# A change to a kernel

A Trainium2 kernel in raw Bass for eight cores. Each change is traced through the code before it is run; then its result is given, and at the end why.

## The inputs

The reference program's inputs, by name, type and shape, before any split over the cores:

~~~text
L0_attn_x: float32 [1, 8192, 2048]
L0_attn_Wq: float32 [2048, 2048]
L0_attn_Wk: float32 [512, 2048]
L0_attn_Wv: float32 [512, 2048]
L0_attn_Wo: float32 [2048, 2048]
L0_ffn_W_router: float32 [2048, 8]
L0_ffn_W_gate: float32 [2048, 5504]
L0_ffn_W_up: float32 [2048, 5504]
L0_ffn_W_down: float32 [5504, 2048]
L0_ffn_sA_gate: float32 [2048, 8]
L0_ffn_sB_gate: float32 [8, 5504]
L0_ffn_sA_up: float32 [2048, 8]
L0_ffn_sB_up: float32 [8, 5504]
L0_ffn_sA_down: float32 [5504, 8]
L0_ffn_sB_down: float32 [8, 2048]
L0_ffn_A_gate: float32 [8, 2048, 8]
L0_ffn_B_gate: float32 [8, 8, 5504]
L0_ffn_A_up: float32 [8, 2048, 8]
L0_ffn_B_up: float32 [8, 8, 5504]
L0_ffn_A_down: float32 [8, 5504, 8]
L0_ffn_B_down: float32 [8, 8, 2048]
L0_ffn_expert_bias: float32 [8]
~~~

## The kernel

This version passes the check below. Parts that the changes do not touch are left out, as marked.

~~~python
import numpy as np
import ml_dtypes
from contextlib import ExitStack
import concourse.bass as bass
import concourse.mybir as mybir
from concourse.bass_utils import run_bass_kernel_spmd
F32 = mybir.dt.float32
BF16 = mybir.dt.bfloat16
AF = mybir.ActivationFunctionType
ALU = mybir.AluOpType
AX = mybir.AxisListType
BF = ml_dtypes.bfloat16
D = 2048
NT = 8192
NCORE = 8
TPC = NT // NCORE
NMY = TPC // 128
NALL = NT // 128
NH = 16
NKV = 4
HD = 128
KV = 512
DFF = 5504
NDFF = DFF // 128
NCB = D // 128
# ... lines 26 to 31 left out
C_QBIAS = 2
C_VNEPS = 4
RMS_EPS = float(np.finfo(np.float32).eps)
class Tally:
    def __init__(self):
        self.n = 0
    def up(self):
        self.n += 1
        return 1
# ... lines 41 to 48 stand in the diff
    wu_r = nc.dram_tensor("wu_r", [NDFF, 128, D], F32, kind="ExternalInput").ap()
    wd = nc.dram_tensor("wd", [DFF, D], F32, kind="ExternalInput").ap()
    rup = nc.dram_tensor("rup", [D, 152], F32, kind="ExternalInput").ap()
# ... lines 52 to 55 left out
    ebias = nc.dram_tensor("ebias", [128, 8], F32, kind="ExternalInput").ap()
    eye = nc.dram_tensor("eye", [128, 128], BF16, kind="ExternalInput").ap()
    ones = nc.dram_tensor("ones", [128, 128], BF16, kind="ExternalInput").ap()
# ... lines 59 to 67 stand in the diff
    def sem(name):
        return ctx.enter_context(nc.semaphore(name))
# ... lines 70 to 86 stand in the diff
    ln1 = [at(CONST0 + 1568 + 32 * i, f"ln1_{i}", [128, 8], F32) for i in range(2)]
    ln2 = [at(CONST0 + 1632 + 32 * i, f"ln2_{i}", [128, 8], F32) for i in range(2)]
# ... lines 89 to 108 stand in the diff
    vnT_sb = at(R0 + 53248, "vnT_sb", [128, NKV * TPC], BF16)
    dsum_sb = at(R0 + 61440, "dsum_sb", [32, 512], F32)
    rdn_sb = at(R0 + 63488, "rdn_sb", [128, 512], F32)
# ... lines 112 to 141 left out
    WDQ = [R0 + 24576, R0 + 28672] + [R0 + 4096 * i for i in range(6)] + [L0 + 4096 * i for i in range(5)]
    wdq_sb = [at(a, f"wdq_sb{i}", [128, 4 * 512], BF16) for i, a in enumerate(WDQ)]
    ffn_sb = xn2T
# ... lines 145 to 161 stand in the diff
    yT_ps = ps(bC, "yT_ps", [128, 512], F32)
    dn_ps = ps(bC, "dn_ps", [128, 512], F32)
    bC.close()
# ... lines 165 to 174 left out
    t2_ps = ps(d1P, "t2_ps", [72, TPC], F32)
    d1P.close()
    d2P = ExitStack()
# ... lines 178 to 199 stand in the diff
    y_done, yraw_done = sem("y_done"), sem("yraw_done")
    dsum_done, ydiv_done, yv_done = sem("dsum_done"), sem("ydiv_done"), sem("yv_done")
    dot_done, dot_read, corr_done = sem("dot_done"), sem("dot_read"), sem("corr_done")
# ... lines 203 to 216 left out
    d_var, d_neg, d_rstd, out_done, out_stored = sem("d_var"), sem("d_neg"), sem("d_rstd"), sem("out_done"), sem("out_stored")
    dve_seq = sem("dve_seq")
    act_seq = sem("act_seq")
# ... lines 220 to 225 stand in the diff
    SLOT, SLOT_BEFORE, DOT_SLOT, DOT_BEFORE = {}, {}, {}, {}
    holders = []
    for i in range(NGR + 2):
# ... lines 229 to 231 left out
        if i - 2 in DOT_AT:
            h = DOT_AT[i - 2]
            DOT_SLOT[h], DOT_BEFORE[h] = len(holders) % 3, holders[-3]
            holders.append(("dots", h))
    NCORR = NH + 1
# ... lines 237 to 261 stand in the diff
                s.wait_ge(dn_done, 16 * (h - 1))
            s.dma_start(out=qth[h % 2][:, :], in_=qtd[:, h * TPC:(h + 1) * TPC]).then_inc(qth_in[h % 2], 16)
        s.wait_ge(dn_done, 8 * 24)
        for t in range(2):
            s.dma_start(out=xa2[t][:, :], in_=x_my[t * 128:(t + 1) * 128, :]).then_inc(xr_in[t], 16)
# ... lines 267 to 279 left out
        for q in range(NMY):
            for hf in range(2):
                s.wait_ge(out_done, 2 * q + hf + 1)
                s.dma_start(out=out[q * 128:(q + 1) * 128, hf * 1024:(hf + 1) * 1024],
                            in_=x2r[q % 3][:, hf * 1024:(hf + 1) * 1024]).then_inc(out_stored, 16)
            if q + 3 < NMY:
                s.wait_ge(out_stored, 32 * (q + 1))
# ... lines 287 to 299 stand in the diff
                        in_=rows(woT)[:, cq * 4:(cq + 1) * 4, :]).then_inc(wo_in, 16)
        def gate_up(n):
            g.dma_start(out=cat(wg_sb[n % 4][:, :], NCB), in_=rows(wg_r[n])).then_inc(wgu_in[n % 4], 16)
            g.dma_start(out=cat(wu_sb[n % 4][:, :], NCB), in_=rows(wu_r[n])).then_inc(wgu_in[n % 4], 16)
        def down(n):
# ... lines 305 to 307 left out
            g.dma_start(out=cat(wdq_sb[n % 13][:, 0:nd * 512], nd),
                        in_=rows(wd[f0 * 128:(f0 + nd) * 128, j * 512:(j + 1) * 512])).then_inc(wd_in[n % 13], 16)
# ... lines 310 to 329 left out
        for n in range(13, NQ * NCH):
            g.wait_ge(dch_done, n - 12)
# ... lines 332 to 431 stand in the diff
            v.tensor_tensor(dv_sb[:, lo:hi], dots, vnT, ALU.mult).then_inc(dot_read, 1)
            v.wait_ge(dot_read, k)
            v.tensor_tensor(YT_sb[:, h * TPC + lo: h * TPC + hi], yTs_sb[:, lo:hi], dv_sb[:, lo:hi],
                            ALU.subtract).then_inc(corr_done, 1)
        for u in range(NU):
# ... lines 437 to 447 left out
            for j in range(1, 4):
                v.wait_ge(dve_seq, dv.n)
                add = v.tensor_tensor(dsum_sb[:, :], dn_ps[32 * j:32 * j + 32, :], dsum_sb[:, :], ALU.add)
# ... lines 451 to 539 left out
        for j in range(NQ):
            for q in range(NMY):
# ... lines 542 to 545 left out
                if j == NQ - 1:
# ... lines 547 to 552 left out
                    for hf in range(2):
                        x2 = x2r[q % 3][:, hf * 1024:(hf + 1) * 1024]
                        v.tensor_scalar(x2, x2, 1.0, ln3[b][:, 5:6], ALU.mult, ALU.add).then_inc(dve_seq, dv.up())
                        v.wait_ge(dve_seq, dv.n)
                        v.scalar_tensor_tensor(x2, ffn_sb[:, q * D + hf * 1024: q * D + (hf + 1) * 1024], ln3[b][:, 3:4],
                                               x2, ALU.mult, ALU.add).then_inc(out_done, 1)
    def scalar(a):
        ac = Tally()
        def rstd(dst, src, tmp, scale, eps):
            a.activation(tmp, src, AF.Ln, scale=scale, bias=eps).then_inc(act_seq, ac.up())
            a.wait_ge(act_seq, ac.n)
# ... lines 564 to 615 stand in the diff
                a.wait_ge(dn_done, (G - 8) // 4 + 1)
            a.activation(P_sb[G % 8][:, :], S_ps[SLOT[G]][:, :], AF.Exp).then_inc(e_done, 1)
        def router_exp(t):
# ... lines 619 to 621 left out
            a.activation(r_ex[t % 2][:, :], rps[:, 0:8], AF.Exp, scale=-1.0).then_inc(lex_done, 1)
        def factors_out(t):
            a.wait_ge(tgT_mm, t + 1)
            a.activation(cat(tgu_sb[:, :], 3)[:, :, t * 128:(t + 1) * 128], cat(tgT_ps, 3), AF.Copy).then_inc(tgT_done, 1)
# ... lines 626 to 629 left out
        for t in range(NMY):
# ... lines 631 to 648 left out
            for hf in range(2):
                a.activation(xn2b[:, hf * 1024:(hf + 1) * 1024], xa2[b][:, hf * 1024:(hf + 1) * 1024], AF.Identity,
                             scale=ln2[b][:, 3:4], bias=ln2[b][:, 5:6]).then_inc(xn2_done, 1)
# ... lines 652 to 667 left out
        for j in range(NQ):
            for q in range(NMY):
                a.wait_ge(q_done, j * NMY + q + 1)
                a.activation(ffn_sb[:, q * D + j * 512: q * D + (j + 1) * 512], ops[q][:, :], AF.Copy).then_inc(ffn_done, 1)
                if j == NQ - 1:
# ... lines 673 to 676 left out
                    rstd(ln3[b][:, 3:4], ln3[b][:, 1:2], ln3[b][:, 2:3], 1.0, ln_eps).then_inc(act_seq, ac.up())
                    a.wait_ge(d_neg, q + 1)
                    a.wait_ge(act_seq, ac.n)
# ... lines 680 to 763 stand in the diff
                h, qb = divmod(u, 2)
# ... lines 765 to 770 stand in the diff
                                   qth[h % 2][:, qb * 512:(qb + 1) * 512], start=True, stop=True)
                mm.then_inc(s_done, 1)
            if i >= 2:
                G = i - 2
                u, g = divmod(G, NG)
                kvh = u // (2 * NKV)
# ... lines 777 to 782 stand in the diff
                                   P_sb[G % 8][:, j * 512:(j + 1) * 512], start=(kt == 0), stop=(kt == NALL - 1))
                if g == NG - 1:
                    mm.then_inc(y_done, 1)
                if g % 4 == 3:
                    if g == 3 and u >= 1:
                        te.wait_ge(dsum_done, u)
                    for k in range(8):
                        c = 32 * (k % 4)
                        mm = te.matmul(dn_ps[c:c + 32, :], ones_sb[:, 0:32],
                                       P_sb[(G - 3 + k // 2) % 8][:, (k % 2) * 512:(k % 2 + 1) * 512],
                                       start=(g == 3 and k < 4), stop=(g == NG - 1 and k >= 4), tile_position=(0, c))
                    mm.then_inc(dn_done, 1)
                if G in DOT_AT:
# ... lines 796 to 798 left out
                    for half in range(2 if h < NH - 1 else 1):
                        mm = te.matmul(S_ps[DOT_SLOT[h]][:, half * 512:(half + 1) * 512], ones_sb[:, :],
                                       yv_sb[:, half * 512:(half + 1) * 512], start=True, stop=True)
                    mm.then_inc(dot_done, 1)
        def x2_transposes(t, r):
# ... lines 804 to 808 left out
            for j in range(8):
                c = r * 8 + j
                mm = te.transpose(ctp[:, j * 128:(j + 1) * 128], xn2b[:, c * 128:(c + 1) * 128], eye_sb[:, :])
            mm.then_inc(x2tp_done, 1)
        def router_mm(t):
# ... lines 814 to 817 left out
            for cb in range(NCB):
                mm = te.matmul(rps[:, :], xn2T[:, cb * TPC + t * 128: cb * TPC + (t + 1) * 128],
                               rup_sb[:, cb * 152:(cb + 1) * 152], start=(cb == 0), stop=(cb == NCB - 1))
            mm.then_inc(r_mm, 1)
        def factors_T(t):
# ... lines 823 to 825 left out
            for k in range(3):
                mm = te.transpose(tgT_ps[:, k * 128:(k + 1) * 128], tgu[t % 2][:, k * 72:(k + 1) * 72], eye_sb[:, :])
# ... lines 828 to 830 left out
        for t in range(NMY):
            for oc in range(4):
# ... lines 833 to 841 left out
                for cb in range(NCB):
                    mm = te.matmul(cps[f % 6][:, :], YT_sb[:, cb * TPC + t * 128: cb * TPC + (t + 1) * 128],
# ... lines 844 to 893 left out
        def down_mm(n, q):
            ch = n % NCH
            for dd in range(min(4, NDFF - ch * 4)):
                f = ch * 4 + dd
                mm = te.matmul(ops[q][:, :], hid[:, f * TPC + q * 128: f * TPC + (q + 1) * 128],
# ... lines 899 to 903 left out
        for j in range(NQ - 1):
            for ch in range(NCH):
                n = j * NCH + ch
                te.wait_ge(wd_in[n % 13], 16 * (n // 13 + 1))
                for q in range(NMY):
# ... lines 909 to 914 left out
                    mm = down_mm(n, q)
# ... lines 916 to 932 left out
        block.tensor(tensor)
    return nc
# ... lines 935 to 949 stand in the diff
                         np.asarray(I["L0_ffn_A_up"], f32).transpose(1, 0, 2).reshape(D, 64)], axis=1)
    rup = np.ascontiguousarray(np.concatenate([np.asarray(I["L0_ffn_W_router"], f32), ug, uu], axis=1))
# ... lines 952 to 959 left out
    ebias = np.ascontiguousarray(np.broadcast_to(np.asarray(I["L0_ffn_expert_bias"], f32).reshape(1, 8), (128, 8)))
    consts = np.zeros((128, 8), f32)
    consts[:, C_EPS_LN] = 1e-5
    consts[:, C_EPS_RMS] = RMS_EPS
# ... lines 964 to 970 stand in the diff
    in_maps = []
    for c in range(NCORE):
# ... lines 973 to 982 left out
~~~

## The check

Each version is built for the chip and then run in the instruction-level simulator with its race detector on. The run must end, and the outputs must be finite and agree with the reference within bounds. A version can fail by a data race, a semaphore race, a deadlock, NaN or inf, wrong values, a read of memory that it has not written, or a refusal by the build. The simulator fills memory that was never written with NaN and refuses most reads of bytes that still belong to an earlier tile.

## Change 1, to the kernel above

~~~diff
--- before.py
+++ after.py
@@ -41,8 +41,8 @@
 def build():
     nc = bass.Bass("TRN2", target_bir_lowering=False)
     x_my = nc.dram_tensor("x_my", [NT, D], F32, kind="ExternalInput").ap()
-    wqT = nc.dram_tensor("wqT", [D, D], F32, kind="ExternalInput").ap()
-    wkT = nc.dram_tensor("wkT", [D, KV], F32, kind="ExternalInput").ap()
+    wq_r = nc.dram_tensor("wq_r", [NH, 128, D], F32, kind="ExternalInput").ap()
+    wk_r = nc.dram_tensor("wk_r", [NKV, 128, D], F32, kind="ExternalInput").ap()
     wvT = nc.dram_tensor("wvT", [D, KV], F32, kind="ExternalInput").ap()
     woT = nc.dram_tensor("woT", [D, D], F32, kind="ExternalInput").ap()
     wg_r = nc.dram_tensor("wg_r", [NDFF, 128, D], F32, kind="ExternalInput").ap()
@@ -59,9 +59,7 @@
     consts = nc.dram_tensor("consts", [128, 8], F32, kind="ExternalInput").ap()
     out = nc.dram_tensor("out", [TPC, D], F32, kind="ExternalOutput").ap()
     qtd = nc.dram_tensor("qtd", [128, NH * TPC], BF16, kind="Internal").ap()
-    ktd = nc.dram_tensor("ktd", [128, NKV * TPC], BF16, kind="Internal").ap()
     vnd = nc.dram_tensor("vnd", [128, NKV * TPC], BF16, kind="Internal").ap()
-    vld = nc.dram_tensor("vld", [128, NMY * KV], BF16, kind="Internal").ap()
     ctx = ExitStack()
     def ps(st, name, shape, dt):
         return st.enter_context(nc.psum_tensor(name, shape, dt))
@@ -70,17 +68,15 @@
     def at(off, name, shape, dt):
         return nc.alloc_sbuf_tensor_at(name, shape, dt, offset=off)
     CONST0 = 16512
-    R0 = 18560
+    R0 = CONST0 + 1792
     KV0 = 98272
     UP0 = KV0 + 65536
     TOP0 = UP0 + 32768
     eye_sb = at(CONST0, "eye_sb", [128, 128], BF16)
     ones_sb = at(CONST0 + 288, "ones_sb", [128, 128], BF16)
     consts_sb = at(CONST0 + 1056, "consts_sb", [128, 8], F32)
-    st8 = [at(CONST0 + 1120 + 32 * i, f"st8_{i}", [128, 8], F32) for i in range(2)]
-    rv4 = at(CONST0 + 1184, "rv4", [128, 4], F32)
-    rk4 = [at(CONST0 + 1216 + 32 * i, f"rk4_{i}", [128, 4], F32) for i in range(2)]
-    rq16 = at(CONST0 + 1280, "rq16", [128, 16], F32)
+    lnA = [at(CONST0 + 1120 + 32 * i, f"lnA{i}", [128, 8], F32) for i in range(4)]
+    rv4 = [at(CONST0 + 1248 + 32 * i, f"rv4_{i}", [128, 4], F32) for i in range(2)]
     nshift = at(CONST0 + 1344, "nshift", [128, 8], F32)
     bst1 = at(CONST0 + 1376, "bst1", [128, 24], F32)
     bst2 = at(CONST0 + 1472, "bst2", [128, 24], F32)
@@ -89,20 +85,20 @@
     ln3 = [at(CONST0 + 1696 + 32 * i, f"ln3_{i}", [128, 8], F32) for i in range(2)]
     ebias_sb = at(CONST0 + 1760, "ebias_sb", [128, 8], F32)
     wv_sb = at(R0, "wv_sb", [128, NCB * KV], BF16)
-    wk_sb = at(R0 + 16384, "wk_sb", [128, NCB * KV], BF16)
-    xa = [at(R0 + 32768 + 8192 * i, f"xa{i}", [128, D], F32) for i in range(3)]
-    xn = [at(R0 + 57344 + 4096 * i, f"xn{i}", [128, D], BF16) for i in range(2)]
-    xnT = [at(R0 + 65536 + 4096 * i, f"xnT{i}", [128, D], BF16) for i in range(2)]
-    khat = [at(R0 + 73728 + 1024 * i, f"khat{i}", [128, KV], BF16) for i in range(2)]
-    wq_sb = at(KV0, "wq_sb", [128, NCB * D], BF16)
-    qtstage = at(KV0 + 65536, "qtstage", [128, NH * TPC], BF16)
-    qhat = at(KV0 + 98304, "qhat", [128, D], BF16)
-    ktl_sb = at(KV0 + 102400, "ktl_sb", [128, NKV * TPC], BF16)
-    vl_sb = at(KV0 + 110592, "vl_sb", [128, NMY * KV], BF16)
-    vnTl_sb = at(KV0 + 118784, "vnTl_sb", [128, NKV * TPC], BF16)
-    vnh = [at(KV0 + 126976 + 1024 * i, f"vnh{i}", [128, KV], BF16) for i in range(2)]
+    wk_sb = at(R0 + 16384, "wk_sb", [128, NKV * D], BF16)
+    xa = [at(R0 + 32768 + 8192 * i, f"xa{i}", [128, D], F32) for i in range(2)]
+    xn = [at(R0 + 49152 + 4096 * i, f"xn{i}", [128, D], BF16) for i in range(2)]
+    xnT_sb = at(R0 + 57344, "xnT_sb", [128, NCB * 512], BF16)
+    sq_sb = [at(R0 + 73728 + 1024 * i, f"sq_sb{i}", [128, 512], BF16) for i in range(2)]
+    qst = [at(R0 + 75776 + 1024 * i, f"qst{i}", [128, 512], BF16) for i in range(2)]
+    rr_sb = at(R0 + 77824, "rr_sb", [128, 512], F32)
     KV_sb = at(KV0, "KV_sb", [128, NKV * 2 * NT], BF16)
     KVh = KV_sb[:, :].rearrange("p (h w) -> p h w", h=NKV)
+    KVp = KV_sb[:, :].rearrange("p (k w) -> p k w", k=2 * NKV)
+    xown = lambda cb: KVp[:, cb // 4, 2048 + (cb % 4) * TPC: 2048 + (cb % 4 + 1) * TPC]
+    wqb = lambda h: KVp[:, h, 6144:8192] if h < 4 else KVp[:, 4 + (h - 4) // 3, 2048 * ((h - 4) % 3 + 1):2048 * ((h - 4) % 3 + 2)]
+    vnh = lambda t: KVp[:, t, 1024:1536]
+    vnT_own = KVp[:, :, 1536:2048]
     YT_sb = at(R0, "YT_sb", [128, NH * TPC], BF16)
     qth = [at(R0 + 32768 + 2048 * i, f"qth{i}", [128, TPC], BF16) for i in range(2)]
     P_sb = [at(R0 + 36864 + 2048 * i, f"P_sb{i}", [128, 1024], BF16) for i in range(8)]
@@ -145,17 +141,10 @@
     x2r = [at(a, f"x2r{i}", [128, D], F32) for i, a in enumerate((L0 + 28160, L0 + 36352, GAP0))]
     aC = ExitStack()
     tp_ps = [ps(aC, f"tp_ps{i}", [128, 1024], BF16) for i in range(2)]
-    a0w = ExitStack()
-    qps = ps(a0w, "qps", [128, D], F32)
-    vps = ps(a0w, "vps", [128, KV], F32)
-    kps = ps(a0w, "kps", [128, KV], F32)
-    a0w.close()
-    a1P = ExitStack()
-    kps2 = [ps(a1P, f"kps2_{i}", [128, KV], F32) for i in range(2)]
-    vps2 = [ps(a1P, f"vps2_{i}", [128, KV], F32) for i in range(2)]
-    ktp_ps = ps(a1P, "ktp_ps", [128, KV], BF16)
-    ksq_ps = ps(a1P, "ksq_ps", [128, KV], F32)
-    a1P.close()
+    kq_ps = [ps(aC, f"kq_ps{i}", [128, 512], F32) for i in range(3)]
+    ssq_ps = ps(aC, "ssq_ps", [128, 512], F32)
+    vnT_ps = ssq_ps[:, 0:256].bitcast(BF16)
+    v_ps = [ps(aC, f"v_ps{i}", [128, KV], F32) for i in range(2)]
     aC.close()
     bC = ExitStack()
     S_ps = [ps(bC, f"S_ps{i}", [128, 1024], F32) for i in range(3)]
@@ -178,22 +167,16 @@
     opb = [ps(d2P, f"opb{i}", [128, 512], F32) for i in range(NMY)]
     ops = [opb[i] for i in (6, 7, 2, 3, 0, 1, 4, 5)]
     consts_in = sem("consts_in")
-    x_in = [sem(f"x_in{i}") for i in range(3)]
-    wv_in, wq_in, wk_in = sem("wv_in"), sem("wq_in"), sem("wk_in")
-    ssq_done = sem("ssq_done")
-    var_done = sem("var_done")
-    rstd_done = sem("rstd_done")
-    xn_done = sem("xn_done")
-    xtr_done = sem("xtr_done")
-    xnT_done = sem("xnT_done")
-    qkv_done = sem("qkv_done")
-    qsq_done, qred_done = sem("qsq_done"), sem("qred_done")
-    ksq_done, kred_done = sem("ksq_done"), sem("kred_done")
-    vsq_done, vred_done = sem("vsq_done"), sem("vred_done")
-    krms_done, rms_done = sem("krms_done"), sem("rms_done")
-    hat_done = sem("hat_done")
-    hatT_ps_done, hatT_done = sem("hatT_ps_done"), sem("hatT_done")
-    own_stored, own_back = sem("own_stored"), sem("own_back")
+    x_in = [sem(f"x_in{i}") for i in range(2)]
+    wv_in, wk_in = [sem(f"wv_in{i}") for i in range(4)], sem("wk_in")
+    wq_in = [sem(f"wq_in{i}") for i in range(4)]
+    a_var, a_neg, xn_done = sem("a_var"), sem("a_neg"), sem("xn_done")
+    xtr_done, xnT_done = sem("xtr_done"), sem("xnT_done")
+    v_done, vev_done = sem("v_done"), sem("vev_done")
+    vsq_done, vred_done, rv_done, vnh_done, vnt_done = sem("vsq_done"), sem("vred_done"), sem("rv_done"), sem("vnh_done"), sem("vnt_done")
+    kq_done, sq_done, ssq_done, rr_done, ssq_free = sem("kq_done"), sem("sq_done"), sem("ssq_done"), sem("rr_done"), sem("ssq_free")
+    vn_stored = sem("vn_stored")
+    q_stored = [sem(f"q_stored{i}") for i in range(2)]
     qth_in = [sem("qth_in0"), sem("qth_in1")]
     vn_in = sem("vn_in")
     s_done, e_done, dn_done = sem("s_done"), sem("e_done"), sem("dn_done")
@@ -220,6 +203,21 @@
     SEQ = [(n, nh) for nh in range(2) for n in range(3)] + [(n, nh) for n in range(3, NDFF) for nh in range(2)]
     LAST = {n: max(s for s, k in enumerate(SEQ) if k[0] == n) for n in range(NDFF)}
     NS = len(SEQ)
+    NB = NALL // 4
+    JOBS = [("k", b, j) for b in range(4) for j in range(NKV)] + [("q", hf, h) for h in range(NH) for hf in range(2)] \
+        + [("k", b, j) for b in range(4, NB) for j in range(NKV)]
+    JOB = {k: i for i, k in enumerate(JOBS)}
+    Q0 = JOB["q", 0, 0]
+    USES = []
+    for b in range(NB):
+        if 1 <= b <= 2:
+            USES.append(("vn", 4 * b - 1))
+        if b < 2:
+            USES += [("vn", 4 * b + k) for k in range(3)]
+        USES += [("job", JOB["k", b, j]) for j in range(NKV)]
+        if b == 3:
+            USES += [("job", Q0 + k) for k in range(2 * NH)]
+    FREED = {k: i + 1 for i, k in enumerate(USES)}
     NGR = NU * NG
     DOT_AT = {(2 * h + 2) * NG + 16: h for h in range(NH - 1)}
     DOT_AT[(NU - 1) * NG + 16] = NH - 1
@@ -237,25 +235,26 @@
     cat = lambda ap, c: ap.rearrange("p (c o) -> p c o", c=c)
     rows = lambda ap: ap.rearrange("(c p) o -> p c o", p=128)
     def sync(s):
-        for t in range(NMY + 3):
-            if t >= 3:
-                s.wait_ge(xn_done, t - 2)
-            s.dma_start(out=xa[t % 3][:, :], in_=x_my[t * 128:(t + 1) * 128, :]).then_inc(x_in[t % 3], 16)
-        s.wait_ge(hatT_done, 4 * NMY)
-        s.dma_start(out=qtd[:, :], in_=qtstage[:, :]).then_inc(own_stored, 16)
-        s.dma_start(out=ktd, in_=ktl_sb[:, :]).then_inc(own_stored, 16)
-        s.dma_start(out=vld, in_=vl_sb[:, :]).then_inc(own_stored, 16)
-        s.dma_start(out=vnd, in_=vnTl_sb[:, :]).then_inc(own_stored, 16)
-        s.wait_ge(own_stored, 64)
-        s.dma_start(out=KVh[:, :, 0:TPC], in_=cat(ktd, NKV)).then_inc(own_back, 16)
-        for j in range(NKV):
-            s.dma_start(out=cat(KVh[:, j, NT:NT + TPC], NMY),
-                        in_=cat(vld, NMY)[:, :, j * 128:(j + 1) * 128]).then_inc(own_back, 16)
-        for t in range(NMY + 3, NALL):
-            s.wait_ge(xn_done, t - 2)
-            s.dma_start(out=xa[t % 3][:, :], in_=x_my[t * 128:(t + 1) * 128, :]).then_inc(x_in[t % 3], 16)
-        s.wait_ge(hatT_done, 4 * NMY + (NALL - NMY))
+        for t in range(NALL):
+            if t == 14:
+                s.wait_ge(ssq_free, FREED["vn", NMY - 1])
+                s.dma_start(out=cat(vnd, 2 * NKV), in_=vnT_own).then_inc(vn_stored, 16)
+            if t == 21:
+                for k in range(2 * NH):
+                    h, hf = divmod(k, 2)
+                    s.wait_ge(ssq_free, FREED["job", Q0 + k])
+                    s.dma_start(out=qtd[:, h * TPC + hf * 512: h * TPC + (hf + 1) * 512],
+                                in_=qst[k % 2][:, :]).then_inc(q_stored[k % 2], 16)
+            if t >= 2:
+                s.wait_ge(xn_done, t - 1)
+            s.dma_start(out=xa[t % 2][:, :], in_=x_my[t * 128:(t + 1) * 128, :]).then_inc(x_in[t % 2], 16)
+        for k in range(2):
+            s.wait_ge(q_stored[k], 16 * NH)
+        s.wait_ge(vn_stored, 16)
+        s.wait_ge(xn_done, NALL - 1)
         s.dma_start(out=qth[0][:, :], in_=qtd[:, 0:TPC]).then_inc(qth_in[0], 16)
+        s.wait_ge(v_done, NALL)
+        s.wait_ge(kq_done, len(JOBS))
         s.dma_start(out=vnT_sb[:, :], in_=vnd).then_inc(vn_in, 16)
         for h in range(1, NH):
             if h >= 2:
@@ -287,13 +286,12 @@
                 s.dma_start(out=x2r[q % 3][:, :], in_=out[(q + 3) * 128:(q + 4) * 128, :]).then_inc(x2_in[q % 3], 16)
         s.wait_ge(out_stored, 32 * NMY)
     def gpsimd(g):
-        g.dma_start(out=eye_sb[:, :], in_=eye).then_inc(consts_in, 16)
-        g.dma_start(out=ones_sb[:, :], in_=ones).then_inc(consts_in, 16)
-        g.dma_start(out=ebias_sb[:, :], in_=ebias).then_inc(consts_in, 16)
-        g.dma_start(out=consts_sb[:, :], in_=consts).then_inc(consts_in, 16)
-        g.dma_start(out=cat(wv_sb[:, :], NCB), in_=rows(wvT)).then_inc(wv_in, 16)
-        g.dma_start(out=cat(wq_sb[:, :], NCB), in_=rows(wqT)).then_inc(wq_in, 16)
-        g.dma_start(out=cat(wk_sb[:, :], NCB), in_=rows(wkT)).then_inc(wk_in, 16)
+        for c in range(4):
+            g.dma_start(out=cat(wv_sb[:, c * 4 * KV:(c + 1) * 4 * KV], 4), in_=rows(wvT)[:, 4 * c:4 * c + 4, :]).then_inc(wv_in[c], 16)
+        for j in range(NKV):
+            g.dma_start(out=wk_sb[:, j * D:(j + 1) * D], in_=wk_r[j]).then_inc(wk_in, 16)
+        for h in range(NH):
+            g.dma_start(out=wqb(h), in_=wq_r[h]).then_inc(wq_in[h // 4], 16)
         g.wait_ge(dn_done, 8 * 16)
         for cq in range(4):
             g.dma_start(out=cat(wo_sb[:, cq * 4 * D:(cq + 1) * 4 * D], 4),
@@ -332,100 +330,94 @@
             down(n)
     def vector(v):
         dv = Tally()
-        def moments(src, st, ssq, cnt):
-            v.wait_ge(ssq, cnt)
-            v.wait_ge(dve_seq, dv.n)
-            v.tensor_tensor(st[:, 2:3], st[:, 0:1], st[:, 0:1], ALU.mult).then_inc(dve_seq, dv.up())
-            v.wait_ge(dve_seq, dv.n)
-            return v.scalar_tensor_tensor(st[:, 2:3], st[:, 2:3], -1.0 / D, st[:, 1:2], ALU.mult, ALU.add)
-        def neg_mean_rstd(st):
-            v.tensor_tensor(st[:, 5:6], st[:, 0:1], st[:, 3:4], ALU.mult).then_inc(dve_seq, dv.up())
-            v.wait_ge(dve_seq, dv.n)
-            v.tensor_scalar(st[:, 5:6], st[:, 5:6], -1.0 / D, None, ALU.mult).then_inc(dve_seq, dv.up())
-            v.wait_ge(dve_seq, dv.n)
-        def a_sum(t):
-            v.wait_ge(x_in[t % 3], 16 * (t // 3 + 1))
-            v.tensor_reduce(st8[t % 2][:, 0:1], xa[t % 3][:, :], AX.X, ALU.add).then_inc(dve_seq, dv.up())
-            moments(xa[t % 3], st8[t % 2], ssq_done, t + 1).then_inc(var_done, 1)
-        def a_norm(t):
-            st = st8[t % 2]
-            v.wait_ge(rstd_done, t + 1)
-            if t >= 2:
-                v.wait_ge(xtr_done, 2 * (t - 1))
-            neg_mean_rstd(st)
-            v.tensor_scalar(xn[t % 2][:, :], xa[t % 3][:, :], st[:, 3:4], st[:, 5:6],
-                            ALU.mult, ALU.add).then_inc(xn_done, 1)
-        def a_xT(t, r):
-            v.wait_ge(xtr_done, 2 * t + r + 1)
-            if t >= 2:
-                v.wait_ge(qkv_done, t - 1)
-            v.tensor_copy(xnT[t % 2][:, r * 1024:(r + 1) * 1024], tp_ps[r][:, :]).then_inc(xnT_done, 1)
+        def x_stats(t):
+            if t >= NALL:
+                return
+            st = lnA[t % 4]
+            v.wait_ge(x_in[t % 2], 16 * (t // 2 + 1))
+            for k in range(4):
+                v.bn_stats(bst1[:, 6 * k:6 * k + 6], xa[t % 2][:, k * 512:(k + 1) * 512]).then_inc(dve_seq, dv.up())
+            v.wait_ge(dve_seq, dv.n)
+            v.bn_aggr(st[:, 0:2], bst1[:, :]).then_inc(a_var, 1)
+            v.wait_ge(a_var, t + 1)
+            v.tensor_scalar(st[:, 4:5], st[:, 0:1], -1.0, None, ALU.mult).then_inc(a_neg, 1)
+        def xT_out(t):
+            if t >= NALL:
+                return
+            b, k = divmod(t, 4)
+            for r in range(2):
+                v.wait_ge(xtr_done, 2 * t + r + 1)
+                if t < NMY:
+                    v.tensor_copy(KVp[:, 2 * r:2 * r + 2, 2048:6144].rearrange("p k (c q) -> p k c q", c=4)[:, :, :, t * 128:(t + 1) * 128],
+                                  tp_ps[r][:, :].rearrange("p (k c q) -> p k c q", k=2, c=4)).then_inc(xnT_done, 1)
+                    continue
+                if t >= NMY + 4:
+                    v.wait_ge(v_done, t - 3)
+                    v.wait_ge(kq_done, JOB["k", b - 1, NKV - 1] + 1)
+                v.tensor_copy(cat(xnT_sb[:, :], NCB)[:, 8 * r:8 * r + 8, k * 128:(k + 1) * 128],
+                              cat(tp_ps[r][:, :], 8)).then_inc(xnT_done, 1)
+        def scale(i):
+            kind, b, j = JOBS[i]
+            v.wait_ge(rr_done, i + 1)
+            if kind == "k":
+                if b == 3:
+                    v.wait_ge(vn_stored, 16)
+                dst = KVh[:, j, b * 512:(b + 1) * 512]
+            else:
+                k = i - Q0
+                if k >= 2:
+                    v.wait_ge(q_stored[k % 2], 16 * (k // 2))
+                dst = qst[k % 2][:, :]
+            v.tensor_tensor(dst, kq_ps[i % 3][:, :], rr_sb[:, :], ALU.mult).then_inc(ssq_free, 1)
+        def vn_scale(t):
+            v.wait_ge(vsq_done, t + 1)
+            v.tensor_reduce(rv4[t % 2][:, :], cat(qst[t % 2][:, :], NKV), AX.X, ALU.add).then_inc(vred_done, 1)
+            v.wait_ge(rv_done, t + 1)
+            r = rv4[t % 2][:, :].rearrange("p (h o) -> p h o", o=1).broadcast_to([128, NKV, 128])
+            v.tensor_tensor(cat(vnh(t), NKV), cat(v_ps[t % 2][:, :], NKV), r, ALU.mult).then_inc(vnh_done, 1)
+        def vnT_out(t):
+            v.wait_ge(vnt_done, t + 1)
+            dst = KVp[:, :, 1536:2048].rearrange("p (j b) q -> p j b q", b=2)[:, :, t // 4, (t % 4) * 128:(t % 4 + 1) * 128]
+            v.tensor_copy(dst, cat(vnT_ps, NKV)).then_inc(ssq_free, 1)
         v.wait_ge(consts_in, 64)
-        for t in range(NMY):
-            b = t % 2
-            a_sum(t)
-            a_norm(t)
-            for r in range(2):
-                a_xT(t, r)
-            v.wait_ge(qsq_done, t + 1)
-            v.tensor_reduce(rq16[:, :], qhat[:, :].rearrange("p (h d) -> p h d", h=16), AX.X, ALU.add).then_inc(qred_done, 1)
-            v.wait_ge(ksq_done, t + 1)
-            v.tensor_reduce(rk4[b][:, :], khat[b][:, :].rearrange("p (h d) -> p h d", h=4), AX.X, ALU.add).then_inc(kred_done, 1)
-            v.wait_ge(vsq_done, t + 1)
-            v.tensor_reduce(rv4[:, :], vl_sb[:, t * KV:(t + 1) * KV].rearrange("p (h d) -> p h d", h=4),
-                            AX.X, ALU.add).then_inc(vred_done, 1)
-            v.wait_ge(rms_done, t + 1)
-            for h in range(NH):
-                v.tensor_scalar(qhat[:, h * 128:(h + 1) * 128], qps[:, h * 128:(h + 1) * 128],
-                                rq16[:, h:h + 1], None, ALU.mult)
-            for j in range(NKV):
-                v.tensor_scalar(khat[b][:, j * 128:(j + 1) * 128], kps[:, j * 128:(j + 1) * 128],
-                                rk4[b][:, j:j + 1], None, ALU.mult)
-                v.tensor_scalar(vnh[b][:, j * 128:(j + 1) * 128],
-                                vps[:, j * 128:(j + 1) * 128], rv4[:, j:j + 1], None, ALU.mult)
-            v.tensor_copy(vl_sb[:, t * KV:(t + 1) * KV], vps[:, :]).then_inc(hat_done, 1)
-            for r in range(2):
-                v.wait_ge(hatT_ps_done, 4 * t + r + 1)
-                v.tensor_copy(qtstage[:, :].rearrange("p (h q) -> p h q", h=NH)[:, r * 8:(r + 1) * 8, t * 128:(t + 1) * 128],
-                              tp_ps[r][:, :].rearrange("p (j q) -> p j q", j=8)).then_inc(hatT_done, 1)
-            for r, dst in ((0, ktl_sb), (1, vnTl_sb)):
-                v.wait_ge(hatT_ps_done, 4 * t + 3 + r)
-                v.tensor_copy(cat(dst[:, :], NKV)[:, :, t * 128:(t + 1) * 128],
-                              cat(tp_ps[r][:, 0:KV], NKV)).then_inc(hatT_done, 1)
-        for i in range(NMY - 2, NALL + 3):
-            t = i + 2
-            if NMY <= t < NALL:
-                a_sum(t)
-            t = i + 1
-            if NMY <= t < NALL:
-                a_norm(t)
-            t = i
-            if NMY <= t < NALL:
-                for r in range(2):
-                    v.wait_ge(xtr_done, 2 * t + 2)
-                    v.wait_ge(qkv_done, t - 1)
-                    v.tensor_copy(xnT[t % 2][:, r * 1024:(r + 1) * 1024], tp_ps[r][:, :]).then_inc(xnT_done, 1)
-            t = i - 2
-            if NMY <= t < NALL:
-                b = t % 2
-                v.wait_ge(krms_done, t + 1)
-                if t >= NMY + 2:
-                    v.wait_ge(hatT_ps_done, 4 * NMY + t - 1 - NMY)
-                for j in range(NKV):
-                    v.tensor_scalar(khat[b][:, j * 128:(j + 1) * 128], kps2[b][:, j * 128:(j + 1) * 128],
-                                    rk4[b][:, j:j + 1], None, ALU.mult)
-                if t < NMY + 2:
-                    v.wait_ge(own_back, 80)
-                v.tensor_copy(KVh[:, :, NT + t * 128:NT + (t + 1) * 128], cat(vps2[b][:, :], NKV)).then_inc(hat_done, 1)
-            t = i - 3
-            if NMY <= t < NALL:
-                v.wait_ge(hatT_ps_done, 4 * NMY + t + 1 - NMY)
-                v.tensor_copy(KVh[:, :, t * 128:(t + 1) * 128], cat(ktp_ps[:, :], NKV)).then_inc(hatT_done, 1)
-            t = i - 1
-            if NMY <= t < NALL:
-                v.wait_ge(ksq_done, t + 1)
-                v.tensor_reduce(rk4[t % 2][:, :], ksq_ps[:, :].rearrange("p (h d) -> p h d", h=4),
-                                AX.X, ALU.add).then_inc(kred_done, 1)
+        x_stats(0)
+        x_stats(1)
+        xT_out(0)
+        x_stats(2)
+        x_stats(3)
+        for b in range(NB):
+            t = 4 * b
+            xT_out(t + 1)
+            if b >= 1:
+                scale(JOB["k", b, 0] - 1)
+            if 1 <= b <= 2:
+                vn_scale(t - 1)
+            x_stats(t + 4)
+            xT_out(t + 2)
+            if b < 2:
+                vn_scale(t)
+            if 1 <= b <= 2:
+                vnT_out(t - 1)
+            xT_out(t + 3)
+            if b < 2:
+                vn_scale(t + 1)
+                vnT_out(t)
+            x_stats(t + 5)
+            if b < 2:
+                vn_scale(t + 2)
+                vnT_out(t + 1)
+            x_stats(t + 6)
+            if b < 2:
+                vnT_out(t + 2)
+            scale(JOB["k", b, 0])
+            x_stats(t + 7)
+            scale(JOB["k", b, 1])
+            xT_out(t + 4)
+            scale(JOB["k", b, 2])
+            if b == 3:
+                for k in range(2 * NH):
+                    scale(Q0 + k - 1)
+        scale(len(JOBS) - 1)
         def correct(h, dots, lo, hi, k):
             vnT = vnT_sb[:, (h // NKV) * TPC + lo: (h // NKV) * TPC + hi]
             v.wait_ge(dot_done, k)
@@ -564,52 +556,86 @@
             return a.activation(dst, tmp, AF.Exp, scale=-0.5)
         ln_eps = consts_sb[:, C_EPS_LN:C_EPS_LN + 1]
         rms_eps = consts_sb[:, C_EPS_RMS:C_EPS_RMS + 1]
-        def a_ssq(t):
-            a.wait_ge(x_in[t % 3], 16 * (t // 3 + 1))
+        def x_norm(t):
+            if t >= NALL:
+                return
+            st = lnA[t % 4]
+            a.wait_ge(a_var, t + 1)
+            rstd(st[:, 3:4], st[:, 1:2], st[:, 2:3], 1.0, ln_eps).then_inc(act_seq, ac.up())
+            a.wait_ge(a_neg, t + 1)
+            a.wait_ge(act_seq, ac.n)
+            a.activation(st[:, 5:6], st[:, 4:5], AF.Copy, scale=st[:, 3:4]).then_inc(act_seq, ac.up())
+            a.wait_ge(act_seq, ac.n)
             if t >= 2:
                 a.wait_ge(xtr_done, 2 * (t - 1))
-            a.activation(xn[t % 2][:, :], xa[t % 3][:, :], AF.Square, accum_out=st8[t % 2][:, 1:2]).then_inc(ssq_done, 1)
-        def a_rstd(t):
-            st = st8[t % 2]
-            a.wait_ge(var_done, t + 1)
-            rstd(st[:, 3:4], st[:, 2:3], st[:, 4:5], 1.0 / D, ln_eps).then_inc(rstd_done, 1)
+            a.activation(xn[t % 2][:, :], xa[t % 2][:, :], AF.Identity, scale=st[:, 3:4], bias=st[:, 5:6]).then_inc(xn_done, 1)
+        def v_out(t):
+            a.wait_ge(v_done, t + 1)
+            if t < NMY:
+                a.activation(qst[t % 2][:, :], v_ps[t % 2][:, :], AF.Square).then_inc(vsq_done, 1)
+            elif t < NMY + 4:
+                a.wait_ge(vnt_done, NMY)
+            elif t < NMY + 8:
+                a.wait_ge(vn_stored, 16)
+            a.activation(KVh[:, :, NT + t * 128:NT + (t + 1) * 128], cat(v_ps[t % 2][:, :], NKV), AF.Copy).then_inc(vev_done, 1)
+        def v_norm(t):
+            a.wait_ge(vred_done, t + 1)
+            rstd(rv4[t % 2][:, :], rv4[t % 2][:, :], rv4[t % 2][:, :], 1.0, consts_sb[:, C_VNEPS:C_VNEPS + 1]).then_inc(rv_done, 1)
+        def square(i):
+            a.wait_ge(kq_done, i + 1)
+            if i >= 2:
+                a.wait_ge(ssq_done, i - 1)
+            a.activation(sq_sb[i % 2][:, :], kq_ps[i % 3][:, :], AF.Square).then_inc(sq_done, 1)
+        def root(i):
+            a.wait_ge(ssq_done, i + 1)
+            a.activation(ssq_ps[:, :], ssq_ps[:, :], AF.Ln, scale=1.0 / HD, bias=rms_eps).then_inc(act_seq, ac.up())
+            a.wait_ge(act_seq, ac.n)
+            if JOBS[i][0] == "q":
+                a.activation(rr_sb[:, :], ssq_ps[:, :], AF.Exp, scale=-0.5, bias=consts_sb[:, C_QBIAS:C_QBIAS + 1]).then_inc(rr_done, 1)
+            else:
+                a.activation(rr_sb[:, :], ssq_ps[:, :], AF.Exp, scale=-0.5).then_inc(rr_done, 1)
+        a.dma_start(out=consts_sb[:, :], in_=consts).then_inc(consts_in, 16)
+        a.dma_start(out=eye_sb[:, :], in_=eye).then_inc(consts_in, 16)
+        a.dma_start(out=ones_sb[:, :], in_=ones).then_inc(consts_in, 16)
+        a.dma_start(out=ebias_sb[:, :], in_=ebias).then_inc(consts_in, 16)
         a.wait_ge(consts_in, 64)
-        for t in range(NMY):
-            b = t % 2
-            a_ssq(t)
-            a_rstd(t)
-            a.wait_ge(qkv_done, t + 1)
-            if t >= 1:
-                a.wait_ge(hatT_ps_done, 4 * t - 2)
-            a.activation(qhat[:, :], qps[:, :], AF.Square).then_inc(qsq_done, 1)
-            a.wait_ge(qred_done, t + 1)
-            a.activation(rq16[:, :], rq16[:, :], AF.Ln, scale=1.0 / HD, bias=rms_eps).then_inc(act_seq, ac.up())
-            a.wait_ge(act_seq, ac.n)
-            a.activation(rq16[:, :], rq16[:, :], AF.Exp, scale=-0.5, bias=consts_sb[:, C_QBIAS:C_QBIAS + 1])
-            if t >= 2:
-                a.wait_ge(hatT_ps_done, 4 * (t - 1))
-            a.activation(khat[b][:, :], kps[:, :], AF.Square).then_inc(ksq_done, 1)
-            a.wait_ge(kred_done, t + 1)
-            rstd(rk4[b][:, :], rk4[b][:, :], rk4[b][:, :], 1.0 / HD, rms_eps).then_inc(krms_done, 1)
-            a.activation(vl_sb[:, t * KV:(t + 1) * KV], vps[:, :], AF.Square).then_inc(vsq_done, 1)
-            a.wait_ge(vred_done, t + 1)
-            rstd(rv4[:, :], rv4[:, :], rv4[:, :], 1.0, consts_sb[:, C_VNEPS:C_VNEPS + 1]).then_inc(rms_done, 1)
-        for i in range(NMY - 2, NALL + 3):
-            t = i - 2
-            if NMY <= t < NALL:
-                a.wait_ge(kred_done, t + 1)
-                rstd(rk4[t % 2][:, :], rk4[t % 2][:, :], rk4[t % 2][:, :], 1.0 / HD, rms_eps).then_inc(krms_done, 1)
-            t = i + 2
-            if NMY <= t < NALL:
-                a_ssq(t)
-            t = i + 1
-            if NMY <= t < NALL:
-                a_rstd(t)
-            t = i - 1
-            if NMY <= t < NALL:
-                a.wait_ge(qkv_done, t + 1)
-                a.wait_ge(kred_done, t)
-                a.activation(ksq_ps[:, :], kps2[t % 2][:, :], AF.Square).then_inc(ksq_done, 1)
+        x_norm(0)
+        x_norm(1)
+        x_norm(2)
+        for b in range(NB):
+            t = 4 * b
+            x_norm(t + 3)
+            if 1 <= b <= 2:
+                v_norm(t - 1)
+            v_out(t)
+            if b == 4:
+                root(JOB["k", b, 0] - 1)
+            x_norm(t + 4)
+            if b < 2:
+                v_norm(t)
+            v_out(t + 1)
+            x_norm(t + 5)
+            if b < 2:
+                v_norm(t + 1)
+            v_out(t + 2)
+            i = JOB["k", b, 0]
+            square(i)
+            if b < 2:
+                v_norm(t + 2)
+            square(i + 1)
+            root(i)
+            x_norm(t + 6)
+            square(i + 2)
+            root(i + 1)
+            square(i + 3)
+            root(i + 2)
+            v_out(t + 3)
+            root(i + 3)
+            if b == 3:
+                square(Q0)
+                for k in range(1, 2 * NH):
+                    square(Q0 + k)
+                    root(Q0 + k - 1)
         for G in range(NU * NG):
             a.wait_ge(s_done, G + 1)
             if G >= 8:
@@ -680,84 +706,101 @@
                     a.activation(ln3[b][:, 5:6], ln3[b][:, 4:5], AF.Identity, scale=ln3[b][:, 3:4],
                                  bias=nshift[:, q:q + 1]).then_inc(d_rstd, 1)
     def tensor(te):
-        te.wait_ge(consts_in, 64)
-        for t in range(NMY):
-            b = t % 2
+        def x_transposes(t):
+            if t >= NALL:
+                return
             te.wait_ge(xn_done, t + 1)
-            if t >= 1:
-                te.wait_ge(hatT_done, 4 * t)
             for r in range(2):
+                if t >= 1:
+                    te.wait_ge(xnT_done, 2 * (t - 1) + r + 1)
                 for j in range(8):
                     c = r * 8 + j
-                    mm = te.transpose(tp_ps[r][:, j * 128:(j + 1) * 128], xn[b][:, c * 128:(c + 1) * 128], eye_sb[:, :])
+                    mm = te.transpose(tp_ps[r][:, j * 128:(j + 1) * 128], xn[t % 2][:, c * 128:(c + 1) * 128], eye_sb[:, :])
                 mm.then_inc(xtr_done, 1)
-            te.wait_ge(xnT_done, 2 * t + 2)
-            if t == 0:
-                te.wait_ge(wq_in, 16)
-                te.wait_ge(wv_in, 16)
-                te.wait_ge(wk_in, 16)
-            else:
-                te.wait_ge(hat_done, t)
+        def v_mm(t):
+            if t >= 2:
+                te.wait_ge(vev_done, t - 1)
+            if 2 <= t < NMY + 2:
+                te.wait_ge(vnh_done, t - 1)
             for cb in range(NCB):
-                lhs = xnT[b][:, cb * 128:(cb + 1) * 128]
-                for oc in range(4):
-                    te.matmul(qps[:, oc * 512:(oc + 1) * 512], lhs, wq_sb[:, cb * D + oc * 512: cb * D + (oc + 1) * 512],
-                              start=(cb == 0), stop=(cb == NCB - 1))
-                te.matmul(vps[:, :], lhs, wv_sb[:, cb * KV:(cb + 1) * KV], start=(cb == 0), stop=(cb == NCB - 1))
-                mm = te.matmul(kps[:, :], lhs, wk_sb[:, cb * KV:(cb + 1) * KV], start=(cb == 0), stop=(cb == NCB - 1))
-            mm.then_inc(qkv_done, 1)
-            te.wait_ge(hat_done, t + 1)
-            for r in range(2):
-                for j in range(8):
-                    h = r * 8 + j
-                    mm = te.transpose(tp_ps[r][:, j * 128:(j + 1) * 128], qhat[:, h * 128:(h + 1) * 128], eye_sb[:, :])
-                mm.then_inc(hatT_ps_done, 1)
-            te.wait_ge(hatT_done, 4 * t + 1)
+                if cb % 8 == 0:
+                    te.wait_ge(xnT_done, 2 * t + cb // 8 + 1)
+                if t == 0 and cb % 4 == 0:
+                    te.wait_ge(wv_in[cb // 4], 16)
+                if t < NMY:
+                    lhs = xown(cb)[:, t * 128:(t + 1) * 128]
+                else:
+                    lhs = xnT_sb[:, cb * 512 + (t % 4) * 128: cb * 512 + (t % 4 + 1) * 128]
+                mm = te.matmul(v_ps[t % 2][:, :], lhs, wv_sb[:, cb * KV:(cb + 1) * KV], start=(cb == 0), stop=(cb == NCB - 1))
+            mm.then_inc(v_done, 1)
+        def vn_transposes(t):
+            te.wait_ge(vnh_done, t + 1)
+            if FREED["vn", t] >= 2:
+                te.wait_ge(ssq_free, FREED["vn", t] - 1)
             for j in range(NKV):
-                mm = te.transpose(tp_ps[0][:, j * 128:(j + 1) * 128], khat[b][:, j * 128:(j + 1) * 128], eye_sb[:, :])
-            mm.then_inc(hatT_ps_done, 1)
-            te.wait_ge(hatT_done, 4 * t + 2)
-            for j in range(NKV):
-                mm = te.transpose(tp_ps[1][:, j * 128:(j + 1) * 128], vnh[b][:, j * 128:(j + 1) * 128], eye_sb[:, :])
-            mm.then_inc(hatT_ps_done, 1)
-        for i in range(NMY - 2, NALL + 3):
-            t = i
-            if NMY <= t < NALL:
-                te.wait_ge(xn_done, t + 1)
-                te.wait_ge(xnT_done, 2 * t)
-                if t == NMY:
-                    te.wait_ge(hatT_done, 4 * NMY)
-                for r in range(2):
-                    for j in range(8):
-                        c = r * 8 + j
-                        mm = te.transpose(tp_ps[r][:, j * 128:(j + 1) * 128], xn[t % 2][:, c * 128:(c + 1) * 128], eye_sb[:, :])
-                    mm.then_inc(xtr_done, 1)
-            t = i - 3
-            if NMY <= t < NALL:
-                te.wait_ge(hat_done, t + 1)
-                if t > NMY:
-                    te.wait_ge(hatT_done, 4 * NMY + t - NMY)
-                for j in range(NKV):
-                    mm = te.transpose(ktp_ps[:, j * 128:(j + 1) * 128], khat[t % 2][:, j * 128:(j + 1) * 128], eye_sb[:, :])
-                mm.then_inc(hatT_ps_done, 1)
-            t = i - 1
-            if NMY <= t < NALL:
-                te.wait_ge(xnT_done, 2 * t + 2)
-                if t >= NMY + 2:
-                    te.wait_ge(ksq_done, t - 1)
-                    te.wait_ge(hat_done, t - 1)
-                for cb in range(NCB):
-                    lhs = xnT[t % 2][:, cb * 128:(cb + 1) * 128]
-                    te.matmul(kps2[t % 2][:, :], lhs, wk_sb[:, cb * KV:(cb + 1) * KV], start=(cb == 0), stop=(cb == NCB - 1))
-                    mm = te.matmul(vps2[t % 2][:, :], lhs, wv_sb[:, cb * KV:(cb + 1) * KV],
-                                   start=(cb == 0), stop=(cb == NCB - 1))
-                mm.then_inc(qkv_done, 1)
+                mm = te.transpose(vnT_ps[:, j * 128:(j + 1) * 128], vnh(t)[:, j * 128:(j + 1) * 128], eye_sb[:, :])
+            mm.then_inc(vnt_done, 1)
+        def job(i):
+            kind, b, j = JOBS[i]
+            if i >= 3:
+                te.wait_ge(ssq_free, FREED["job", i - 3])
+            if i == 0:
+                te.wait_ge(wk_in, 64)
+            if kind == "q" and b == 0 and j % 4 == 0:
+                te.wait_ge(wq_in[j // 4], 64)
+            if kind == "k":
+                te.wait_ge(xnT_done, 8 * (b + 1))
+            for cb in range(NCB):
+                if kind == "q":
+                    w, x = wqb(j)[:, cb * 128:(cb + 1) * 128], xown(cb)[:, b * 512:(b + 1) * 512]
+                else:
+                    w = wk_sb[:, j * D + cb * 128: j * D + (cb + 1) * 128]
+                    x = xown(cb)[:, b * 512:(b + 1) * 512] if b < 2 else xnT_sb[:, cb * 512:(cb + 1) * 512]
+                mm = te.matmul(kq_ps[i % 3][:, :], w, x, start=(cb == 0), stop=(cb == NCB - 1))
+            mm.then_inc(kq_done, 1)
+        def squares_sum(i):
+            te.wait_ge(sq_done, i + 1)
+            if FREED["job", i] >= 2:
+                te.wait_ge(ssq_free, FREED["job", i] - 1)
+            te.matmul(ssq_ps[:, :], ones_sb[:, :], sq_sb[i % 2][:, :], start=True, stop=True).then_inc(ssq_done, 1)
+        te.wait_ge(consts_in, 64)
+        x_transposes(0)
+        for b in range(NB):
+            t = 4 * b
+            i = JOB["k", b, 0]
+            x_transposes(t + 1)
+            v_mm(t)
+            if b == 4:
+                squares_sum(i - 1)
+            if 1 <= b <= 2:
+                vn_transposes(t - 1)
+            x_transposes(t + 2)
+            v_mm(t + 1)
+            if b < 2:
+                vn_transposes(t)
+            x_transposes(t + 3)
+            v_mm(t + 2)
+            if b < 2:
+                vn_transposes(t + 1)
+            job(i)
+            if b < 2:
+                vn_transposes(t + 2)
+            x_transposes(t + 4)
+            for k in range(1, NKV):
+                job(i + k)
+                squares_sum(i + k - 1)
+            v_mm(t + 3)
+            squares_sum(i + NKV - 1)
+            if b == 3:
+                job(Q0)
+                for k in range(1, 2 * NH):
+                    job(Q0 + k)
+                    squares_sum(Q0 + k - 1)
         def buffer_free(holder):
             if holder is not None and holder[0] == "scores":
                 te.wait_ge(e_done, holder[1] + 1)
             elif holder is not None:
                 te.wait_ge(dot_read, holder[1] + 1)
-        te.wait_ge(hatT_done, 4 * NMY + NALL - NMY)
         for i in range(NGR + 2):
             if i < NGR:
                 u, g = divmod(i, NG)
@@ -765,6 +808,10 @@
                 if qb == 0 and g == 0:
                     te.wait_ge(qth_in[h % 2], 16 * (h // 2 + 1))
                 buffer_free(SLOT_BEFORE[i])
+                if i == 0:
+                    te.wait_ge(xnT_done, 2 * NALL)
+                if 1 <= i <= 2:
+                    te.wait_ge(ssq_free, len(USES) - 2 + i)
                 for j in range(2):
                     kt = 2 * g + j
                     mm = te.matmul(S_ps[SLOT[i]][:, j * 512:(j + 1) * 512], KVh[:, h // NKV, kt * 128:(kt + 1) * 128],
@@ -777,6 +824,8 @@
                 te.wait_ge(e_done, G + 1)
                 if g == 0 and u >= 1:
                     te.wait_ge(yraw_done, u)
+                if G == 0:
+                    te.wait_ge(vev_done, NALL)
                 for j in range(2):
                     kt = 2 * g + j
                     mm = te.matmul(yT_ps[:, :], KVh[:, kvh, NT + kt * 128:NT + (kt + 1) * 128],
@@ -935,15 +984,16 @@
 def prep_inputs(I):
     f32 = np.float32
     x = np.ascontiguousarray(np.asarray(I["L0_attn_x"], dtype=f32).reshape(NT, D))
-    wqT = np.ascontiguousarray(np.asarray(I["L0_attn_Wq"], f32).T)
-    wkT = np.ascontiguousarray(np.asarray(I["L0_attn_Wk"], f32).T)
+    blocks = lambda w, n: np.ascontiguousarray(w.reshape(NCB, 128, n, 128).transpose(2, 1, 0, 3).reshape(n, 128, D))
+    wq_r = blocks(np.asarray(I["L0_attn_Wq"], f32).T, NH)
+    wk_r = blocks(np.asarray(I["L0_attn_Wk"], f32).T, NKV)
     wvT = np.ascontiguousarray(np.asarray(I["L0_attn_Wv"], f32).T)
     woT = np.ascontiguousarray(np.asarray(I["L0_attn_Wo"], f32).T)
     wg = np.asarray(I["L0_ffn_W_gate"], f32)
     wu = np.asarray(I["L0_ffn_W_up"], f32)
     wd = np.ascontiguousarray(np.asarray(I["L0_ffn_W_down"], f32))
-    wg_r = np.ascontiguousarray(wg.reshape(NCB, 128, NDFF, 128).transpose(2, 1, 0, 3).reshape(NDFF, 128, D))
-    wu_r = np.ascontiguousarray(wu.reshape(NCB, 128, NDFF, 128).transpose(2, 1, 0, 3).reshape(NDFF, 128, D))
+    wg_r = blocks(wg, NDFF)
+    wu_r = blocks(wu, NDFF)
     ug = np.concatenate([np.asarray(I["L0_ffn_sA_gate"], f32),
                          np.asarray(I["L0_ffn_A_gate"], f32).transpose(1, 0, 2).reshape(D, 64)], axis=1)
     uu = np.concatenate([np.asarray(I["L0_ffn_sA_up"], f32),
@@ -964,7 +1014,7 @@
     consts[:, C_QBIAS] = -0.5 * np.log(128.0)
     consts[:, C_VNEPS] = 1e-24
     common = dict(
-        wqT=wqT, wkT=wkT, wvT=wvT, woT=woT, wg_r=wg_r, wu_r=wu_r, wd=wd,
+        wq_r=wq_r, wk_r=wk_r, wvT=wvT, woT=woT, wg_r=wg_r, wu_r=wu_r, wd=wd,
         rup=rup, vbg=vbg, vbu=vbu, udn=udn, vbd=vbd, ebias=ebias,
         eye=np.eye(128, dtype=BF), ones=np.ones((128, 128), BF), consts=consts,
     )
~~~

### Trace

1. Hunks in order.
 - Inputs: `wqT`, `wkT` become `wq_r`, `wk_r`; `ktd`, `vld` go.
 - SBUF: `R0` = CONST0 + 1792; new `lnA`, `rv4`, two-slot `xa`, `xn`, `xnT_sb`, `sq_sb`, `qst`, `rr_sb`; own x, Wq, vn and vnT lie inside `KV_sb` through `KVp`.
 - PSUM: `tp_ps` x2, `kq_ps` x3, `ssq_ps` (aliased by `vnT_ps`), `v_ps` x2.
 - Semaphores replaced; `JOBS`, `USES`, `FREED` added.
 - sync: two-slot x loads, `vnd` store at t = 14, q stores at t = 21.
 - gpsimd: weights in pieces; the constants move to the scalar queue.
 - vector, scalar, tensor: phase A becomes a hand-interleaved schedule over 16 blocks.
 - Attention start: waits on `xnT_done`, `ssq_free`, `vev_done`.
 - Host: `blocks` repacks the weights.

2. SBUF bytes. `ebias_sb` ends at CONST0 + 1792 = 18304 = `R0`. `lnA` covers 1120 to 1248, `rv4` 1248 to 1296, below `nshift` at 1344. `rr_sb` ends at R0 + 79872 = 98176, under KV0 = 98272. `KV_sb` ends at 98272 + 131072 = 229344, under 229376. These fit. The addresses `L0` and `GAP0` are in left-out lines.

3. PSUM: 2 + 3 + 1 + 2 = 8 banks of 2 KiB. `vnT_ps` is 256 fp32 columns viewed as 512 bf16, 1 KiB inside one bank. All fits.

4. Does the overlay in `KVp` destroy live data? Each of the 8 rows has 8192 columns. K and V of the own tokens take columns 0 to 1023, `vnh` 1024 to 1535, `vnT_own` 1536 to 2047, x and Wq 2048 upward. V tiles 8 to 11 overwrite `vnh` after `a.wait_ge(vnt_done, NMY)`; tiles 12 to 15 after `vn_stored`; tile 16 needs `v_done` 17, and `v_mm(16)` is issued behind all 32 q jobs. The Trainium skill's TensorE page says matmuls complete in program order, so the q reads are over by then. K block 3 waits for `vn_stored`. The overlay holds.

5. Is `xnT_sb` overwritten early? `xT_out(12)` waits for `v_done` 9, which is `v_mm(8)`, and for `kq_done` at `JOB["k", 2, 3] + 1`, all four readers of block 2. Tile 63 has the same form. Closed by those two waits.

6. Can a DMA count be met by the wrong transfers? `x_in[t % 2]` has one load in flight, since `s.wait_ge(xn_done, t - 1)` precedes the next load into that slot. `wq_in` and `wk_in` are waited for at their full total of 64, and `wv_in` has one transfer per semaphore. `q_stored[k % 2]` is waited for at 16 * (k // 2) before that slot is refilled. None is ambiguous.

7. The schedule is interleaved by hand on in-order engines, so block b = 0 needs a run by hand. Vector: `x_stats(0)`, `x_stats(1)`, `xT_out(0)`, `x_stats(2)`, `x_stats(3)`, then `xT_out(1)`, `x_stats(4)`, `xT_out(2)`, `vn_scale(0)`, `xT_out(3)`, `vn_scale(1)`, `vnT_out(0)`, `x_stats(5)`. Scalar: `x_norm(0)` to `x_norm(3)`, `v_out(0)`, `x_norm(4)`, `v_norm(0)`, `v_out(1)`, `x_norm(5)`, `v_norm(1)`, `v_out(2)`. Tensor: transposes 0, 1, `v_mm(0)`, transposes 2, `v_mm(1)`, `vn_transposes(0)`, transposes 3, `v_mm(2)`.

8. First trips. `x_norm(2)` needs `a_var` 3 and `xtr_done` 2, both reached. `x_norm(3)` needs `a_var` 4 and `xtr_done` 4; transposes 1 need only `xn_done` 2 and `xnT_done` 2. `x_norm(4)` needs `a_var` 5, from `x_stats(4)`, and `xtr_done` 6, from transposes 2 after `v_mm(0)`. All arrive. `v_norm(0)` needs `vred_done` 1, which `vn_scale(0)` gives before it waits for `rv_done` 1. Tile 0 gets through; `vn_transposes(0)` has FREED 1 and needs no `ssq_free`.

9. Does tile 1 get through as well? `xT_out(3)` waits for transposes 3, which need `xn_done` 4 and `xnT_done` 6; both are reached. `vn_scale(1)` waits for `vsq_done` 2, from `v_out(1)`, reached. It issues the reduction (`vred_done` = 2) and stops at `v.wait_ge(rv_done, t + 1)`, value 2.

10. Who raises `rv_done` to 2? Only `v_norm(1)` on scalar, which stands behind `x_norm(t + 5)` = `x_norm(5)`. That begins with `a.wait_ge(a_var, t + 1)`, value 6. `a_var` is incremented only by `v.bn_aggr(...)` in `x_stats`, once per tile. Before `vn_scale(1)` vector has run `x_stats(0)` to `x_stats(4)`, so `a_var` stands at 5. The sixth increment is in `x_stats(5)`, behind `vn_scale(1)` and `vnT_out(0)` in vector's stream.

11. Could another path break the ring? No other engine increments `a_var` or `rv_done`, and `if t >= NALL: return` does not fire for t = 5. Scalar waits for `a_var` 6 at 5; vector waits for `rv_done` 2 at 1. A wait holds each stream, so timing cannot help. Tensor goes on to `vn_transposes(1)` and stops at `vnh_done` 2; sync stops at load 7, wanting `xn_done` 6 at 5.

12. Is anything met earlier? `bst1` is reused only after `v.wait_ge(a_var, t + 1)`. `qst[0]` is rewritten by `v_out(2)` only after `v_mm(2)`, which waits for `vnh_done` 1, so the reduction of tile 0 has read it. The first `kq_ps` use starts after `vn_transposes(1)` and is never reached. Operands look legal: copies of three free dimensions on vector, bf16 transposes into a bf16 view, fp32 writes by scalar into `ssq_ps`.

13. The attention start, for completeness: `xnT_done` 128 frees banks 0 and 1, `ssq_free` at len(USES) - 1 and len(USES) frees banks 2 to 5, `vev_done` 64 frees 6 and 7. These close, but stand after the stop.

14. Weighing: memory layout, counts and bank hand-over hold where printed. The one fault is the ring between vector at `vn_scale(1)` and scalar at `x_norm(5)`; it is certain on every schedule and falls in the first block. The forecast is a deadlock.

Verdict before the run: it deadlocks (chance of passing: 3 in 100).

### Result

The version deadlocked.

~~~text
DeadlockException: Deadlock detected!
simulate(): machine quiescent with 5 timeline(s) still parked — deadlock:
  Core 0: DVE waits for ACT, ACT waits for DVE.
  Core 0: DVE is stuck at I-773 (EventSemaphore, just before kernel.py:377): rv_done (Sem121) is 1 and must be >= 2. ACT I-3582 (Activation, kernel.py:556) would add 1, but comes 13 instructions after I-3569, where ACT is stuck; 6 more instructions would add to it.
  Core 0: ACT is stuck at I-3569 (EventSemaphore, just before kernel.py:554): a_var (Sem112) is 5 and must be >= 6. DVE I-783 (BNStatsAggregate, kernel.py:341) would add 1, but comes 10 instructions after I-773, where DVE is stuck; 58 more instructions would add to it.
  Core 0: PE is stuck at I-8689 (EventSemaphore, just before kernel.py:741): vnh_done (Sem122) is 1 and must be >= 2. DVE I-774 (TensorTensor, kernel.py:377) would add 1, but comes 1 instruction after I-773, where DVE is stuck; 6 more instructions would add to it.
  Core 0: SP is stuck at I-160 (EventSemaphore, just before kernel.py:250): xn_done (Sem114) is 5 and must be >= 6. ACT I-3578 (Activation, kernel.py:571) would add 1, but comes 9 instructions after I-3569, where ACT is stuck; 58 more instructions would add to it.
  Core 0: PL is stuck at I-489 (EventSemaphore, just before kernel.py:297): dn_done (Sem137) is 0 and must be >= 128. PE I-13062 (Matmult, kernel.py:840) would add 1, but comes 4373 instructions after I-8689, where PE is stuck; 255 more instructions would add to it.
~~~

## Trying a fix

Step 10 found this ring: DVE holds at `rv_done` 1 of 2, ACT at `a_var` 5 of 6. Scalar must issue `v_norm(t + 1)` before `x_norm(t + 5)`, matching vector's `vn_scale(t + 1)` before `x_stats(t + 5)`. The other three `v_norm` calls follow statistics that vector issues earlier.

~~~diff
--- before.py
+++ after.py
@@ -615,7 +615,7 @@
                 v_norm(t)
             v_out(t + 1)
-            x_norm(t + 5)
             if b < 2:
                 v_norm(t + 1)
+            x_norm(t + 5)
             v_out(t + 2)
             i = JOB["k", b, 0]
~~~

After `v_out(1)`, `v_norm(1)` needs only `vred_done` 2, which vector gives before its wait. Vector then reaches `x_stats(5)`, so `a_var` 6 arrives; b = 1 has the same order. No count or address changes. Traced by hand, the later blocks, the q jobs with `q_stored`, and the attention start close. A second fault may lie in code never reached, such as the overlay, numerical bounds or left-out lines, but none was found. Chance of passing: 88 in 100.

The patched version passed the check.

The run confirms that the streams now close; the patched version was not run on a chip. The patch cures the fault and adds no order: `x_stats(t + 5)` already stood behind `vn_scale(t + 1)`, which needs `v_norm(t + 1)`. It gives up no part of the change, and no other place needs mending. "Scalar must issue" is too strong, since the ring could also be opened in vector's order.

## Why change 1 failed

A wait holds everything behind it in that engine's stream, so two streams need an order in which each increment comes before the wait on it; the code and the message show this. Before the change, both engines finished the norms of one of the first `NMY` tiles before they began the next tile's statistics. The Trainium skill's page on debugging hangs gives an unsatisfiable set of semaphore waits as a usual cause, so a chip would hang too (not run).

The trace in hindsight. The forecast was right. Steps 7 to 10 decided it, and they hold: both streams were written out for b = 0, and the two waits of the ring were given their wanted and reached values. Step 11 also placed the stops of PE and sync where the message has them. Step 2 left `L0` and `GAP0` open because their lines are left out. The failing run stopped before most of what steps 4, 5 and 13 concern. The patched version runs to the end and passes the check with the same layout, the same counts and the same attention-start waits.

To carry over. When a per-tile pipeline is interleaved by hand on in-order engines, write out the streams of the engines that wait on each other, for the first block and for each block whose order differs, and check that no wait's increment stands behind a wait which itself needs, directly or through another engine, something later in the first stream. Here vector finished the V norm of tile t + 1 before the statistics of tile t + 5, so scalar had to issue `v_norm(t + 1)` before `x_norm(t + 5)`, unless vector's order was changed.
